# A change to a kernel

A Trainium2 kernel in raw Bass. Each change is traced through the code before it is run; then its result is given, and at the end why.

## The inputs

From the reference program:

~~~python
kernel_name = 'mk_hybrid_d2_jaxref_r8_a70ec0'
~~~

The reference program's inputs, by name, type and shape:

~~~text
L0_attn_a_hidden_states: float32 [8, 256, 256]
L0_attn_a_Wq: float32 [256, 256]
L0_attn_a_Wk: float32 [256, 256]
L0_attn_a_Wv: float32 [256, 256]
L0_attn_a_Wo: float32 [256, 256]
L0_attn_b_Wq: float32 [256, 256]
L0_attn_b_bq: float32 [256]
L0_attn_b_Wk: float32 [256, 256]
L0_attn_b_bk: float32 [256]
L0_attn_b_Wv: float32 [256, 256]
L0_attn_b_bv: float32 [256]
L0_attn_b_Wo: float32 [256, 256]
L0_attn_b_bo: float32 [256]
L0_ffn_weight: float32 [256, 256]
L0_ffn_scale_weight: float32 [256]
L0_ffn_bias: float32 [256]
L1_attn_a_qkv_w: float32 [768, 256]
L1_attn_a_qkv_norm_w: float32 [256]
L1_attn_a_proj_w: float32 [256, 256]
L1_attn_a_proj_norm_w: float32 [256]
L1_attn_a_norm_w: float32 [256]
L1_attn_a_s: float32 [16]
L1_attn_b_Wq: float32 [256, 256]
L1_attn_b_Wk: float32 [256, 256]
L1_attn_b_Wv: float32 [256, 256]
L1_attn_b_Wo: float32 [256, 256]
L1_attn_b_bo: float32 [256]
L1_attn_b_lq1: float32 [8]
L1_attn_b_lq2: float32 [8]
L1_attn_b_lk1: float32 [8]
L1_attn_b_lk2: float32 [8]
L1_ffn_W1: float32 [1024, 256]
L1_ffn_W2: float32 [256, 1024]
L1_ffn_W3: float32 [1024, 256]
~~~

## The kernel

This version passes the check below. Parts that the changes do not touch are left out, as marked.

~~~python
from contextlib import ExitStack
import concourse.bass as bass
from concourse import mybir
F32 = mybir.dt.float32
F32R = mybir.dt.float32r
ALU = mybir.AluOpType
ACT = mybir.ActivationFunctionType
AX = mybir.AxisListType
P = 128
B = 8
S = 256
C = 256
CT = C // P
TT = S // P
HID = 1024
HT = HID // P
# ... lines 17 to 19 left out
ROUND_MAGIC = 1.5 * 2.0 ** 23
F32_MAX = 3.4028234663852886e38
SQRT_MAX = 1.8446742e19
# ... lines 23 to 28 stand in the diff
        self.slots, self.rows, self.groups, self.depth = slots, rows, groups, depth
        self.n_max, self.n_exp, self.n_out, self.scale = n_max, n_exp, n_out, scale
ATTN_A0 = dict(slots=2, rows=64, groups=8, depth=16, n_max=8, n_exp=8, n_out=4, scale=0.25)
RET1 = dict(slots=2, rows=64, groups=8, depth=16, n_max=0, n_exp=8, n_out=4)
ROUNDS = 8
# ... lines 34 to 45 left out
def increments(st):
    n = dict(stats=TT, meanvar=TT, vareps=1, rstd=1, xn=TT, xT=1, xh=1, xl=1, y=1, xres=1)
    if st.name == "ret1":
        n.update(rstd_sq=1, ms2=1, ms2e=1, r2=1, rr=1, xh=CT)
    if st.name in ("ffn0", "attn_b0", "attn_b1"):
        n.update(xbias=1)
    if st.kind == "ffn1":
        n.update(y=0, up=HT // 2, silu=HT // 2, hid=HT // 2, hh=HT // 2, hl=HT // 2, down=HT // 2, xres=TT)
    if st.kind in ("narrow", "wide"):
        n.update(qp=1, kp=1, vp=1, qh=1, ql=1, kh=1, kl=1, vev=1)
        n.update(scoresT=st.n_exp, probs=st.n_exp, pv=st.n_exp, outT=st.n_out, out_tok=st.n_out,
                 normed=st.n_out, aT=1, ah=1, al=1)
        if st.n_max:
            n.update(scores=st.n_max, rowmax=st.n_max, maxT=1, maxh=1, maxl=1, recip=st.n_out)
    if st.kind == "wide":
        n.update(qh=4, ql=4, kh=CT, kl=CT, pv=4)
    if st.kind == "narrow":
        n.update(pv=st.n_out, out_tok=TT, normed=TT, qstore=32, kstore=32, qload=32 * st.slots, kload=32 * st.slots,
                 qload2=32 * st.slots, kload2=32 * st.slots)
        if st.n_max:
# ... lines 66 to 73 stand in the diff
        n.update(ah=CT)
    if st is STAGES[-1]:
        n.update(stored=16)
# ... lines 77 to 81 left out
        self.sem = {k: ctx.enter_context(nc.semaphore(f"s_{k}")) for k in names}
# ... lines 83 to 88 left out
def build(nc, T, out):
    ctx = ExitStack()
    with ctx:
        def sb(name, shape, dt=F32):
            return ctx.enter_context(nc.sbuf_tensor(name, shape, dt))
        def sem(name):
            return ctx.enter_context(nc.semaphore(name))
        sig = Signals(ctx, nc)
        x = sb("x", [P, B, TT * C])
        ident = sb("ident", [P, P])
# ... lines 99 to 102 left out
        with nc.sbuf_tensor("below", [P, 1024], F32), nc.sbuf_tensor("w2_staged", [P, 2, HT, C], F32R) as w2_staged:
            w2_raw = (w2_staged[:, 0], w2_staged[:, 1])
        scratch = sb("scratch", [P, 5120])
        tmpw = scratch[:, 3072:5120]
        W = {}
# ... lines 108 to 111 left out
        with nc.sbuf_tensor("r1_K1", [P, ROUNDS, S], F32R) as r1_K1, nc.sbuf_tensor("r1_V1", [P, TT, 16, 32], F32) as r1_V1, \
                nc.sbuf_tensor("r1_pr2", [P, 1024], F32) as r1_pr2, nc.sbuf_tensor("r1_V2", [P, TT, 16, 32], F32) as r1_V2:
            pass
        with nc.sbuf_tensor("b1_Q", [P, HALVES * GROUP * GROUPS], F32R) as b1_Q:
# ... lines 116 to 123 left out
        with nc.sbuf_tensor("a0_Q2", [P, ROUNDS, S], F32R) as a0_Q2, nc.sbuf_tensor("a0_K1", [P, ROUNDS, S], F32R) as a0_K1, \
                nc.sbuf_tensor("a0_V1", [P, TT, 16, 32], F32) as a0_V1, nc.sbuf_tensor("a0_V2", [P, TT, 16, 32], F32) as a0_V2, \
                nc.sbuf_tensor("a0_pr2", [P, 1024], F32) as a0_pr2, nc.sbuf_tensor("a0_pr3", [P, 1024], F32) as a0_pr3:
            pass
        weights(w1=HID, w3=HID)
        with nc.sbuf_tensor("a0_K2", [P, ROUNDS, S], F32R) as a0_K2, nc.sbuf_tensor("a0_V3", [P, TT, 16, 32], F32) as a0_V3, \
                nc.sbuf_tensor("a0_OS", [P, 3, S], F32) as a0_OS:
            pass
        with nc.sbuf_tensor("mask", [P, 16, S], F32) as mask:
# ... lines 133 to 151 left out
        xn = sb("xn", [P, TT, C])
        xT = (sb("xT_h", [P, CT, S], F32R), sb("xT_l", [P, CT, S], F32R))
# ... lines 154 to 160 stand in the diff
        mx = sb("mx", [P, TT, 32])
# ... lines 162 to 169 stand in the diff
        rec = sb("rec", [P, TT, 8])
        silu_first = sb("silu_first", [P, 1])
        ON = sb("ON", [P, TT, C])
        ON2 = sb("ON2", [P, TT, C])
        sq = sb("sq", [P, TT, C])
# ... lines 175 to 177 left out
        aT = (sb("aT_h", [P, CT, S], F32R), sb("aT_l", [P, CT, S], F32R))
        silu_gate, hidden_f = (q[:].rearrange("p t c -> p (t c)") for q in (ON, ON2))
# ... lines 180 to 188 left out
        OS_rings = {"attn_a0": [OS[:]] + [a0_OS[:, n, :] for n in range(3)],
                    "ret1": [OS[:]] + [scratch[:, 512 + n * S:768 + n * S] for n in range(2)]}
        ON_rings = {"attn_a0": [ON[:]], "ret1": [ON[:], scratch[:, 0:512].rearrange("p (t c) -> p t c", t=TT)]}
# ... lines 192 to 198 stand in the diff
        pa = ctx.enter_context(nc.psum_tensor("pa", [P, 512], F32))
        pb = ctx.enter_context(nc.psum_tensor("pb", [P, 512], F32))
# ... lines 201 to 207 left out
        had_ps, w2_h_done, w2_l_done = sem("had_ps"), sem("w2_h_done"), sem("w2_l_done")
        dve_setup, act_setup, abs_ps, q_scales = sem("dve_setup"), sem("act_setup"), sem("abs_ps"), sem("q_scales")
        abs_in, abs_rows, abs_sum = sem("abs_in"), sem("abs_rows"), sem("abs_sum")
        mask_exp, mask_done, stack_clear = sem("mask_exp"), sem("mask_done"), sem("stack_clear")
# ... lines 212 to 247 left out
            def wait(name, k, alone=apart):
                eng.wait_ge(sig.sem[name], i * per[name] + (base[name] + k))
                if alone:
                    eng.sem_inc(passed, 1)
# ... lines 252 to 259 left out
                eng.wait_ge(sig.sem["xres"], sig.base[s]["xres"])
# ... lines 261 to 272 left out
        def due(g, offset):
            b, r = divmod(g - offset, ROUNDS)
            return [b] if r == 0 and 0 <= b < B else []
# ... lines 276 to 281 left out
            def wait(name, b, k):
                if 0 <= b < B:
                    eng.wait_ge(sig.sem[name], b * per[name] + base[name] + k)
                    if apart:
                        eng.sem_inc(passed, 1)
            return wait
        def joined(q):
            return q.rearrange("p a n -> p (a n)")
# ... lines 290 to 292 left out
        def _(sp):
# ... lines 294 to 315 left out
            for s, st in enumerate(STAGES):
                if st.kind == "narrow":
# ... lines 318 to 320 left out
                    def store(b, low, stored, loaded, parts, dram):
                        wait(low, b, 1)
                        wait(loaded, b - 2, 64)
                        wait(loaded + "2", b - 2, 64)
                        for term in range(2):
                            sp.dma_start(dram[b % 2, :, term].rearrange("u p t -> p u t"), parts[term][:].bitcast(F32))\
                              .then_inc(sig.sem[stored], 16)
# ... lines 328 to 330 left out
                    def load_q(b, half):
                        wait("scoresT", b - len(Qr), 4 * half + 4)
                        wait("scores" if st.n_max else "scoresT", b - 1, 4 * half + 1)
                        wait("qstore", b, 32)
                        arrived = ("qload", "qload2")[half]
                        for u in range(st.slots):
                            r0 = st.rows * u
                            fetch(Qr, b, slice(r0, r0 + 32), half, q_dram[b % 2, u].rearrange("t (d j) n -> (t d) j n", j=ROUNDS), arrived)
                            fetch(Qr, b, slice(r0 + 32, r0 + 48), half, q_dram[b % 2, u, 0].rearrange("(d j) n -> d j n", j=ROUNDS), arrived)
# ... lines 340 to 380 left out
                if st.kind == "tokens":
                    stage_start(sp, s)
                    sp.wait_ge(stack_clear, 2)
                    wait = waits_of(sp, s)
                    Kg = Ks[:].rearrange("p g t -> p (g t)")
                    def store(b, low, stored, loaded, n_loaded, parts, dram):
                        wait(low, b, 1)
                        wait(loaded, b - 2, n_loaded)
                        for term in range(2):
                            for c in range(CT):
                                sp.dma_start(dram[b % 2, term, :, c * P:(c + 1) * P].rearrange("i p g -> p i g"),
                                             parts[term][:, c, :].rearrange("p (i g) -> p i g", i=GROUP).bitcast(F32)).then_inc(sig.sem[stored], 16)
                    def load_q(b):
                        wait("scores", b - 1, TT)
# ... lines 395 to 401 stand in the diff
                    def load_k(b):
                        wait("scores", b - 1, TT)
                        wait("kstore", b, 64)
                        sp.dma_start(Kg[0:32].bitcast(F32), k_groups[b % 2, 0].rearrange("i (d k) g -> (i d) (k g)", d=DEPTH1))\
# ... lines 406 to 429 stand in the diff
                        wait("xres", sig.per[s]["xres"])
                        sp.dma_start(out[i].rearrange("(t p) c -> p t c", p=P), x[:, i, :].rearrange("p (t c) -> p t c", t=TT))\
                          .then_inc(sig.sem["stored"], 16)
                    sp.wait_ge(sig.sem["stored"], sig.total["stored"])
        @block.gpsimd
        def _(pool):
            steps = 0
            def step(ins):
                nonlocal steps
                steps += 1
                ins.then_inc(w_step, 1)
                pool.wait_ge(w_step, steps)
            step(pool.memset(half_pow[:], -0.5))
            def prepare(names):
                for n in names:
# ... lines 445 to 451 left out
                    low = len(W[n]) > 1 and W[n][1]
# ... lines 453 to 462 left out
                    if n == "w2":
                        v = tmpw.rearrange("p (t n) -> p t n", t=HT)
                        h, low = w2_raw
# ... lines 466 to 481 left out
            def cut_mask():
                for h in range(16):
                    pool.wait_ge(mask_exp, h + 1)
                    step(pool.tensor_tensor(mask[:, h, :], mask[:, h, :], caus[:], ALU.mult))
                pool.sem_inc(mask_done, 1)
            def clear_wide():
                for q in (QM[0], QM[1], MT[0][:], MT[1][:]):
                    step(pool.memset(q.bitcast(F32), 0.0))
# ... lines 490 to 495 stand in the diff
                    2: [lambda: prepare(ORDER[5:7]), lambda: prepare(ORDER[7:9]), lambda: prepare(ORDER[9:10]), lambda: prepare(ORDER[10:11]),
                        lambda: prepare(ORDER[11:15]), butterflies, lambda: (cut_mask(), prepare(ORDER[15:]))],
                    5: [clear_blocks]}
            for K in K_rings["attn_a0"]:
                for r in (32, 96):
                    step(pool.memset(K[r:r + 32, :, :].bitcast(F32), 1.0))
                pool.sem_inc(k_ready, 2)
            pool.wait_ge(first_in, 48)
            pool.tensor_scalar(negs[:], negs[:], -1.0, None, ALU.mult).then_inc(negs_done, 1)
            pool.wait_ge(primed, 1)
            for s, st in enumerate(STAGES):
# ... lines 507 to 527 left out
                def norm_scale(b, q, e, r, eps, at):
                    wait, prev = in_stage(pool, s, b)
                    wait(q, 1)
                    pool.tensor_scalar(ssqe[:, at:at + TT], ssq[:, at:at + TT], 1.0 / C, eps, ALU.mult, ALU.add).then_inc(sig.sem[e], 1)
# ... lines 532 to 536 left out
                def token_heads(b):
# ... lines 538 to 543 left out
                    pool.tensor_scalar(ssqe[:], ssq[:], F32_MAX / 16, 1.0 - LAM_INIT, ALU.is_lt, ALU.mult).then_inc(sig.sem["inrange"], 1)
                    wait("inrange", 1)
                    pool.tensor_tensor(hr[:], hr0[:], ssqe[:], ALU.mult).then_inc(sig.sem["hr"], 1)
                    wait("hr", 1)
                    wait("sq", 1)
                    heads = [q[:].rearrange("p t (h d) -> p (t h) d", d=16) for q in (ON, ON2)]
                    pool.tensor_tensor(heads[1], heads[0], hr[:].rearrange("p (h d) -> p h d", d=1).to_broadcast([P, 32, 16]),
# ... lines 551 to 557 stand in the diff
                todo = jobs.get(s, [])
                if st.kind == "narrow":
# ... lines 560 to 570 left out
                                if b in (1, 3):
                                    todo[b // 2]()
# ... lines 573 to 585 stand in the diff
        def evac_out(act, st, wait, prev, o):
            wait("pv", o + 1)
# ... lines 588 to 591 left out
            act.activation(OS[0:65, :], OT[o % 2][0:65, 0:S], ACT.Copy).then_inc(sig.sem["outT"], 1)
        @block.scalar
        def _(act):
# ... lines 595 to 598 left out
            for n in A0:
                act.activation(W[n][0][:], a0_raw[n], ACT.Copy).then_inc(a0_high, 1)
# ... lines 601 to 603 left out
            def narrow(s, st):
# ... lines 605 to 613 left out
                            act.activation(xT[0][:, t, :], pa[:, t * S:(t + 1) * S], ACT.Copy, scale=qkvn[:, t:t + 1]).then_inc(sig.sem["xh"], 1)
                    else:
                        act.activation(joined(xT[0][:]), pa[:], ACT.Copy).then_inc(sig.sem["xh"], 1)
# ... lines 617 to 619 left out
                    act.activation(joined(QT[0][:]), pb[:], ACT.Copy, scale=a).then_inc(sig.sem["qh"], 1)
# ... lines 621 to 623 left out
                    act.activation(joined(KT[0][:]), pa[:], ACT.Copy, scale=a).then_inc(sig.sem["kh"], 1)
# ... lines 625 to 630 left out
                       .then_inc(sig.sem["vev"], 1)
# ... lines 632 to 635 left out
                def probs(b, r):
                    wait("scoresT", b, r + 1)
                    old = b * ROUNDS + r - len(pr)
                    wait("pv", old // ROUNDS, old % ROUNDS // 2 + 1)
                    act.activation(pr[(b * ROUNDS + r) % len(pr)][:], SC[1][:], ACT.Exp, scale=st.scale).then_inc(sig.sem["probs"], 1)
                def out_high(b, o):
                    wait("pv", b, o + 1)
                    n = b * st.n_out + o
                    old = n - len(OSr)
                    wait("out_tok", old // st.n_out, old % st.n_out // 2 + 1)
                    act.activation(OSr[n % len(OSr)], OT[0][:, 0:S], ACT.Copy).then_inc(sig.sem["outT"], 1)
# ... lines 647 to 651 left out
                            act.activation(aT[0][:, t, :], pb[:, t * S:(t + 1) * S], ACT.Copy, scale=projn[:, t:t + 1]).then_inc(sig.sem["ah"], 1)
                    else:
                        act.activation(joined(aT[0][:]), pb[:], ACT.Copy).then_inc(sig.sem["ah"], 1)
                def squares(b, src, at, done):
                    for t in range(TT):
                        ins = act.activation(sq[:, t, :], src[:, t, :], ACT.Square, accum_out=ssq[:, at + t:at + t + 1])
                    ins.then_inc(sig.sem[done], 1)
# ... lines 659 to 702 left out
            def tokens(s, st):
                wait = waits_of(act, s)
                def high(b, out, ps, made, free, n_free, done):
                    wait(made, b, 1)
                    wait(free, b - 1, n_free)
# ... lines 708 to 748 stand in the diff
                if s == 1:
                    act.wait_ge(dve_setup, 2)
                    act.activation(lamp[:, :, 2:3], lamp[:, :, 0:1], ACT.Exp).then_inc(act_setup, 1)
                if st.kind == "ffn1" and s == 5:
                    for t in range(0, HT, 2):
                        act.wait_ge(had_ps, t // 2 + 1)
                        act.activation(W["w2"][0][:, t:t + 2, :].rearrange("p a n -> p (a n)"), OT[t // 2 % 2][:], ACT.Copy)\
                           .then_inc(w2_h_done, 1)
                if st.kind == "wide":
                    act.wait_ge(stack_clear, 1)
                if st.kind == "ffn1":
                    act.activation(silu_first[:], ident[:, 0:1], ACT.Silu)
                if st.kind == "narrow":
# ... lines 762 to 767 stand in the diff
                    act.wait_ge(negs_done, 1)
                fp = front_psum(st)
                def x_high(b):
                    wait, prev = in_stage(act, s, b)
                    wait("xT", 1)
                    prev({"ffn0": "y", "ffn1": "up"}.get(st.kind, "vp"))
                    act.activation(joined(xT[0][:]), fp[0], ACT.Copy).then_inc(sig.sem["xh"], 1)
# ... lines 775 to 822 left out
                            act.activation(prob_bufs[r % 2][:], SC[r % 2][:], ACT.Exp, scale=st.scale).then_inc(sig.sem["probs"], 1)
# ... lines 824 to 830 left out
                        act.activation(joined(aT[0][:]), pa[:], ACT.Copy).then_inc(sig.sem["ah"], 1)
                sequences(act, [x_high, qk_high], back)
        @block.vector
        def _(dve):
# ... lines 835 to 843 left out
            def narrow(s, st):
# ... lines 845 to 883 left out
                        ins.then_inc(sig.sem["xl"], 1)
                    else:
                        dve.tensor_tensor(joined(xT[1][:]), pa[:], joined(xT[0][:]).bitcast(F32), ALU.subtract).then_inc(sig.sem["xl"], 1)
                def low(b, parts, ps, high, done):
                    wait(high, b, 1)
                    dve.scalar_tensor_tensor(out=joined(parts[1][:]), in0=ps[:], scalar=a, in1=joined(parts[0][:]).bitcast(F32),
                                             op0=ALU.mult, op1=ALU.subtract).then_inc(sig.sem[done], 1)
# ... lines 891 to 902 left out
                def masked(b, r):
                    wait("scoresT", b, r + 1)
                    old = b * ROUNDS + r - len(pr)
# ... lines 906 to 909 left out
                    dve.tensor_tensor(to[:, :, 1, P:S], of[:, :, 1, P:S], heads[:, :, 0:P], ALU.mult).then_inc(sig.sem["probs"], 1)
                def heads_out(b, half):
# ... lines 912 to 921 left out
                    dve.reciprocal(rec[:], of[:, :, :, 16]).then_inc(sig.sem["recip"], 1)
# ... lines 923 to 940 left out
                        ins.then_inc(sig.sem["al"], 1)
                    else:
                        dve.tensor_tensor(joined(aT[1][:]), pb[:], joined(aT[0][:]).bitcast(F32), ALU.subtract).then_inc(sig.sem["al"], 1)
# ... lines 944 to 949 left out
                    ins.then_inc(sig.sem["xres"], 1)
# ... lines 951 to 999 left out
            def tokens(s, st):
# ... lines 1001 to 1008 left out
                def normalise(b):
                    wait("rstd", b, 1)
                    wait("xT", b - 1, 1)
                    for t in range(TT):
                        dve.tensor_scalar(xn[:, t, :], x[:, b, t * C:(t + 1) * C], mean_var[:, t, 0:1], rstd[:, t:t + 1],
                                          ALU.subtract, ALU.mult).then_inc(sig.sem["xn"], 1)
                def low(b, out, ps, high, done):
                    wait(high, b, 1)
                    dve.tensor_tensor(joined(out[1][:]), ps[:], joined(out[0][:]).bitcast(F32), ALU.subtract).then_inc(sig.sem[done], 1)
# ... lines 1018 to 1021 left out
                def less_maximum(b, h):
                    wait("scores", b, h + 1)
                    wait("part", b - 1, h + 1)
                    dve.tensor_scalar(prob_bufs[h][:], SC[h][:], F32_MAX, -F32_MAX, ALU.min, ALU.max).then_inc(sig.sem["clamped"], 1)
                    wait("clamped", b, h + 1)
                    dve.tensor_reduce(tok_max[:], view(h), AX.X, ALU.max).then_inc(sig.sem["smax"], 1)
                    wait("smax", b, h + 1)
                    dve.tensor_tensor(view(h), view(h), spread(tok_max[:], P, HALVES), ALU.subtract).then_inc(sig.sem["less"], 1)
                def weights_of(b, h):
                    wait("probs", b, h + 1)
                    dve.tensor_reduce(weight_sum[:, h, :], view(h), AX.X, ALU.add).then_inc(sig.sem["psum"], 1)
                    wait("psum", b, h + 1)
                    dve.reciprocal(weight_sum[:, h, :], weight_sum[:, h, :]).then_inc(sig.sem["recip"], 1)
# ... lines 1035 to 1058 stand in the diff
                def residual(b):
                    wait("y", b, 1)
                    wait("xbias", b, 1)
# ... lines 1062 to 1089 stand in the diff
                ret = st.name == "ret1"
                if s == 1:
# ... lines 1092 to 1096 left out
                    dve.tensor_tensor(lprod, lamv[:, 0:4:2, :], lamv[:, 1:4:2, :], ALU.mult).then_inc(dve_setup, 1)
# ... lines 1098 to 1108 left out
                    dve.tensor_tensor(half_sum[:], ident[:, 0:64], ident[:, 64:128], ALU.add).then_inc(dve_setup, 1)
# ... lines 1110 to 1153 left out
                    dve.tensor_tensor(joined(xT[1][:]), fp[0], joined(xT[0][:]).bitcast(F32), ALU.subtract).then_inc(sig.sem["xl"], 1)
# ... lines 1155 to 1161 left out
                                                 op0=ALU.add, op1=ALU.subtract).then_inc(sig.sem["ql"], 1)
# ... lines 1163 to 1165 left out
                                                 in1=KT[0][:, t, :].bitcast(F32), op0=ALU.add, op1=ALU.subtract).then_inc(sig.sem["kl"], 1)
# ... lines 1167 to 1173 left out
                    ins.then_inc(sig.sem["vev"], 1)
# ... lines 1175 to 1185 left out
                def heads_out(wait, prev, o):
                    wait("out_tok", o + 1)
                    ps = (pb, pa)[o % 2]
                    if o == 0:
                        prev("aT")
                    else:
                        wait("normed", o)
                    pv_ = ps[:, 0:TT * 65].rearrange("p (t c) -> p t c", t=TT)
                    dve.reciprocal(rec[:, :, 0:1], pv_[:, :, 64:65]).then_inc(sig.sem["recip"], 1)
                    wait("recip", o + 1)
                    for t in range(TT):
                        ins = dve.tensor_scalar(ON[:, t, 64 * o:64 * o + 64], pv_[:, t, 0:64], rec[:, t, 0:1], None, ALU.mult)
                    ins.then_inc(sig.sem["normed"], 1)
# ... lines 1199 to 1234 left out
                        dve.tensor_tensor(joined(aT[1][:]), pa[:], joined(aT[0][:]).bitcast(F32), ALU.subtract).then_inc(sig.sem["al"], 1)
# ... lines 1236 to 1243 left out
                            dve.tensor_tensor(xt, xt, ps[:, 0:C].rearrange("p (a c) -> p a c", a=1), ALU.add).then_inc(sig.sem["xres"], 1)
# ... lines 1245 to 1247 left out
                        dve.tensor_tensor(xt, xt, yv, ALU.add).then_inc(sig.sem["xres"], 1)
# ... lines 1249 to 1255 left out
        def _(pe):
            def narrow(s, st, turn, channels_out, tokens_out, w):
# ... lines 1258 to 1261 left out
                def x_turned(b):
                    wait("xn", b, TT)
                    wait("kl", b - 1, 1)
                    if not ret:
                        wait("xres", b - 6, 1)
                    turn(xn, pa, "xT")
                def q_out(b):
                    wait("xl", b, 1)
                    wait("vev", b - 1, 1)
                    wait("al", b - 5, 1)
                    channels_out(pb, wq, "qp")
                def k_out(b):
                    wait("xl", b, 1)
                    if ret:
                        wait("normed", b - 3, TT)
                    channels_out(pa, wk, "kp")
# ... lines 1278 to 1284 left out
                def scores(b, r):
                    loaded(b, r)
                    if r == 0:
                        wait("rowmax", b - 1, ROUNDS)
                    else:
                        wait("rowmax", b, r)
                    k, t = divmod(r, 2)
                    for g in (2 * k, 2 * k + 1):
                        for u in range(2):
                            rows = slice(64 * u, 64 * u + TERMS)
                            ins = pe.matmul(SC[0][:, 512 * u + S * (g % 2):512 * u + S * (g % 2) + S], Qr[b % len(Qr)][rows, g, t * P:(t + 1) * P],
                                            Kr[b % len(Kr)][rows, g, :], start=True, stop=True)
                    ins.then_inc(sig.sem["scores"], 1)
# ... lines 1298 to 1322 left out
                def attend(b, o):
                    if o == 0:
                        wait("vev", b, 1)
                        wait("outT", b - 1, st.n_out)
                    else:
                        wait("outT", b, o)
                    wait("probs", b, 2 * o + 2)
                    for kt in range(TT):
                        t0 = P * kt if ret else 0
                        for n in range(4):
                            r, u = 2 * o + n // 2, n % 2
                            p = pr[(b * ROUNDS + r) % len(pr)][:].rearrange("p (u k t) -> p u k t", u=2, k=TT)
                            ins = pe.matmul(OT[0][32 * n:32 * n + 32, t0:S], Vr[b % len(Vr)][:, kt, 2 * r + u, :], p[:, u, kt, t0:S],
                                            start=kt == 0, stop=kt == 1, tile_position=(0, 32 * n), skip_group_check=True)
                    ins.then_inc(sig.sem["pv"], 1)
                def to_tokens(b, half):
# ... lines 1339 to 1420 left out
            def tokens(s, st, turn, channels_out, tokens_out, w):
                wait = waits_of(pe, s)
                wq, wk, wv, wo = w
                Qg = b1_Q[:].rearrange("p (n g) -> p n g", g=GROUPS)
                Kg = Ks[:].rearrange("p a t -> p (a t)").rearrange("p (k g) -> p k g", g=GROUPS)
                pe.wait_ge(dve_setup, 7)
                def x_turned(b):
                    wait("xn", b, TT)
                    wait("kl", b - 1, 1)
                    turn(xn, pa, "xT")
# ... lines 1431 to 1443 stand in the diff
                        wait("qload", b, 16 * 3 * GROUP)
                        wait("kload", b, 32)
                    wait("clamped", b - 1, h + 1)
                    for n in range(HALVES):
                        g = HALVES * h + n
                        ins = pe.matmul(SC[h][:, 32 * n:32 * n + 32], b1_rows(Qg, g), b1_rows(Kg, g), start=True, stop=True)
# ... lines 1450 to 1508 stand in the diff
            for s, st in enumerate(STAGES):
                stage_start(pe, s)
                split_done(pe, st.name)
                if s == 1:
                    pe.wait_ge(abs_rows, 4)
                    pe.matmul(pb[:, 0:4], ones[:], absum[:], start=True, stop=True).then_inc(abs_ps, 1)
# ... lines 1515 to 1517 left out
                if st.name == "ffn1" and s == 5:
                    for t in range(0, HT, 2):
                        if t >= 4:
                            pe.wait_ge(w2_l_done, t // 2 - 1)
# ... lines 1522 to 1525 left out
                    pe.wait_ge(w2_l_done, HT // 2)
# ... lines 1527 to 1550 left out
                def x_turned(b):
                    wait, prev = in_stage(pe, s, b)
                    wait("xn", TT)
                    if st.kind in ("ffn0", "ffn1"):
                        prev("xl")
                    turn(xn, fp[0], "xT")
# ... lines 1557 to 1566 left out
                def scores(b, r):
                    wait, prev = in_stage(pe, s, b)
                    if r >= 2:
                        wait("rowmax", r - 1)
                    for n in range(4):
                        dst, t = SC[r % 2][:, n * S:(n + 1) * S], r
                        ins = three(pe, dst, [q[:, n, t * P:(t + 1) * P] for q in QM], [q[:, n // 2, :] for q in KT], True, True)
                    ins.then_inc(sig.sem["scores"], 1)
# ... lines 1575 to 1592 left out
                def back(i, ahead):
# ... lines 1594 to 1626 left out
                    if st.kind == "wide":
# ... lines 1628 to 1633 left out
                        def attend(r):
                            wait("probs", r + 1)
                            p = prob_bufs[r % 2][:].rearrange("p (k h t) -> p k h t", k=TT, h=2)
                            for u in range(2):
                                o = 2 * r + u
                                if o >= 2:
                                    wait("outT", o - 1)
                                for kt in range(TT):
                                    ins = pe.matmul(OT[o % 2][0:65, 0:S], Vw[:, kt, o, :], p[:, kt, u, :], start=kt == 0, stop=kt == 1)
                                ins.then_inc(sig.sem["pv"], 1)
                        def to_tokens(o):
                            wait("outT", o + 1)
                            if o >= 2:
                                wait("normed", o - 1)
                            for t in range(TT):
                                ins = pe.transpose((pb, pa)[o % 2][:, t * 65:(t + 1) * 65], OS[0:65, t * P:(t + 1) * P], ident[0:65, 0:65])
                            ins.then_inc(sig.sem["out_tok"], 1)
# ... lines 1651 to 1727 left out
~~~

## The check

Each version is built for the chip and then run in the instruction-level simulator with its race detector on. The run must end, and the outputs must be finite and agree with the reference within bounds. A version can fail by a data race, a semaphore race, a deadlock, NaN or inf, wrong values, a read of memory that it has not written, or a refusal by the build. The simulator fills memory that was never written with NaN and refuses most reads of bytes that still belong to an earlier tile. The race detector takes semaphore waits and drains, with what follows from them, as order. Queue order serves between TensorE's matmuls and transposes, except in the row-tile case below; on another engine it does not order a compute instruction's write after an earlier compute instruction's read, whatever the distance. It also counts as data races, when nothing orders them, two engines on one PSUM bank and 32-partition quadrant, reads included; two matmuls from different row tiles of one tiling mode into one bank and quadrant; and two Pool instructions in which different Q7 cores both read or both write the same 16 partitions, the cores being counted from each operand's start partition. A wait on an engine's compute instruction covers its earlier compute instructions. Most reads of SBUF or PSUM bytes last written under another tensor's name are refused, padding included.

## Change 1, to the kernel above

~~~diff
--- before.py
+++ after.py
@@ -23,6 +23,7 @@
 HALVES, DEPTH1 = 32, 8
 GROUP = 4
 GROUPS = S // GROUP
+BLOCKS = 8
 class Stage:
     def __init__(self, name, kind, slots=0, rows=0, groups=0, depth=0, n_max=0, n_exp=0, n_out=0, scale=1.0):
         self.name, self.kind = name, kind
@@ -66,8 +67,8 @@
             n.update(recip=TT, maxrows=32 * st.slots)
     if st.kind == "tokens":
         n.update(qp=1, kp=1, vp=1, qh=1, ql=1, kh=1, kl=1, vev=1, qstore=64, kstore=64, qload=16 * 3 * GROUP, kload=32)
-        n.update(scores=TT, clamped=TT, smax=TT, less=TT, probs=TT, psum=TT, recip=TT, lamrec=TT, part=TT, dsum=TT, dev=TT,
-                 dstore=16, dload=16 * GROUP, prod=8, summed=8, outT=1, aT=1, ah=1, al=1,
+        n.update(scores=TT, clamped=TT, smax=TT, less=TT, probs=TT, psum=TT, recip=TT, lamrec=TT, part=TT, dT=TT, dTe=TT,
+                 vstore=16, vload=16 * BLOCKS, pv=TT, outT=TT, ostore=16, oload=16 * GROUP, aT=1, ah=1, al=1,
                  clip=1, sq=1, ssq=1, ssqe=1, hpow=1, inrange=1, hr=1, hn=1)
     if st.name == "ret1":
         n.update(n1=1, n2=1, sq1=1, sq2=1, e1=1, e2=1, rn1=1, rn2=1)
@@ -154,7 +155,8 @@
         QT = (sb("QT_h", [P, CT, S], F32R), sb("QT_l", [P, CT, S], F32R))
         KT = (sb("KT_h", [P, CT, S], F32R), sb("KT_l", [P, CT, S], F32R))
         V = sb("V", [P, TT, 16, 32])
-        with nc.sbuf_tensor("b1_dsum", [P, 2, GROUPS * 16], F32) as b1_dsum, nc.sbuf_tensor("b1_V", [P, 4, TT, C], F32) as b1_V:
+        with nc.sbuf_tensor("b1_O", [P, GROUPS * 16], F32) as b1_O, nc.sbuf_tensor("b1_V", [P, 2, TT, C], F32) as b1_V, \
+                nc.sbuf_tensor("b1_DT", [P, BLOCKS, 64], F32) as b1_DT:
             pass
         Qs = sb("Qs", [P, 8 * 2 * S], F32R)
         Ks = sb("Ks", [P, 8, S], F32R)
@@ -162,8 +164,8 @@
         MT = (sb("MT_h", [P, S], F32R), sb("MT_l", [P, S], F32R))
         prob_bufs = [sb(f"pr{i}", [P, TT * 512]) for i in range(2)]
         OS = sb("OS", [P, S])
-        prods = [scratch[:, 1024 * n:1024 * n + 1024] for n in range(4)]
-        b1_D = [scratch[:, 4096 + 512 * n:4608 + 512 * n].rearrange("p (t a b) -> p t a b", t=TT, a=16) for n in range(2)]
+        b1_VB = scratch[:, 0:4096].rearrange("p (q e d) -> p q e d", e=BLOCKS, d=16)
+        o_row = (0, 32, 64, 112)
         b1_P = V[:].rearrange("p a h d -> p (a h d)").rearrange("p (g b) -> p g b", g=GROUPS)
         tok_max, weight_sum = sb("m1", [P, HALVES]), sb("r1", [P, TT, HALVES])
         half_scale, half_sum = sb("half_scale", [P, 1]), sb("half_sum", [P, 64])
@@ -192,7 +194,8 @@
         q_dram = nc.dram_tensor("q_stack", [2, 2, 2, P, S], F32, kind="Internal").ap()
         k_dram = nc.dram_tensor("k_stack", [2, 2, 2, P, S], F32, kind="Internal").ap()
         q_groups = nc.dram_tensor("q_groups", [2, 2, GROUP, C, GROUPS], F32, kind="Internal").ap()
-        d_groups = nc.dram_tensor("d_groups", [2, 64, GROUPS * 16], F32, kind="Internal").ap()
+        o_groups = nc.dram_tensor("o_groups", [2, P, GROUPS * 16], F32, kind="Internal").ap()
+        v_tokens = nc.dram_tensor("v_tokens", [2, S, C], F32, kind="Internal").ap()
         k_groups = nc.dram_tensor("k_groups", [2, 2, GROUP, C, GROUPS], F32, kind="Internal").ap()
         SC = [ctx.enter_context(nc.psum_tensor(f"SC{i}", [P, 1024], F32)) for i in range(2)]
         OT = [ctx.enter_context(nc.psum_tensor(f"OT{i}", [P, 512], F32)) for i in range(2)]
@@ -395,7 +398,7 @@
                         wait("qstore", b, 64)
                         blocks = b1_Q[:].rearrange("p (h i n) -> p h i n", h=2, i=GROUP)
                         for t3, term in enumerate((0, 1, 0)):
-                            for i in range(GROUP):
+                            for i in (0, 1):
                                 r = 32 * t3 + DEPTH1 * i
                                 sp.dma_start(blocks[r:r + DEPTH1, :, i, :].bitcast(F32),
                                              q_groups[b % 2, term, i].rearrange("(d h a) g -> d h (a g)", d=DEPTH1, h=2)).then_inc(sig.sem["qload"], 16)
@@ -406,24 +409,43 @@
                           .then_inc(sig.sem["kload"], 16)
                         sp.dma_start(Kg[32:96].bitcast(F32), k_groups[b % 2].rearrange("t i (d k) g -> (t i d) (k g)", d=DEPTH1))\
                           .then_inc(sig.sem["kload"], 16)
-                    def to_tokens(b):
-                        wait("dev", b, TT)
-                        wait("prod", b - 2, 8)
-                        sp.dma_start(d_groups[b % 2], b1_dsum[0:64, b % 2, :]).then_inc(sig.sem["dstore"], 16)
-                        wait("dstore", b, 16)
+                    def store_v(b):
+                        wait("vev", b, 1)
+                        wait("vload", b - 2, 16 * BLOCKS)
+                        sp.dma_start(v_tokens[b % 2].rearrange("(t p) c -> p t c", p=P), b1_V[:, b % 2]).then_inc(sig.sem["vstore"], 16)
+                    def load_v(b):
+                        wait("vstore", b, 16)
+                        wait("pv", b - 1, TT)
+                        for e in range(BLOCKS):
+                            sp.dma_start(b1_VB[16 * e:16 * e + 16, :, e, :],
+                                         v_tokens[b % 2].rearrange("(q e) (b d) -> e b q d", e=BLOCKS, d=16)[e]).then_inc(sig.sem["vload"], 16)
+                    def store_out(b):
+                        wait("outT", b, TT)
+                        wait("oload", b - 2, 16 * GROUP)
+                        sp.dma_start(o_groups[b % 2], b1_O[:]).then_inc(sig.sem["ostore"], 16)
+                    def load_out(b):
+                        wait("ostore", b, 16)
+                        wait("hn", b - 1, 1)
                         for i in range(GROUP):
                             r = 64 * (i % 2)
-                            sp.dma_start(b1_D[b % 2][r:r + 64, i // 2, :, :],
-                                         d_groups[b % 2, 16 * i:16 * i + 16].rearrange("a (g b) -> g a b", g=GROUPS)).then_inc(sig.sem["dload"], 16)
+                            sp.dma_start(ON[r:r + 64, i // 2, :].rearrange("g (a d) -> g a d", d=16),
+                                         o_groups[b % 2, o_row[i]:o_row[i] + 16].rearrange("a (g d) -> g a d", d=16)).then_inc(sig.sem["oload"], 16)
                     for g in BAND:
-                        for b in due(g, 5):
-                            to_tokens(b)
-                        for b in due(g, -17):
-                            store(b, "ql", "qstore", "qload", 16 * 3 * GROUP, QT, q_groups)
-                        for b in due(g, -13):
-                            store(b, "kl", "kstore", "kload", 32, KT, k_groups)
+                        for b in due(g, -7):
                             load_q(b)
                             load_k(b)
+                        for b in due(g, 9):
+                            store_out(b)
+                        for b in due(g, 1):
+                            load_v(b)
+                        for b in due(g, 11):
+                            load_out(b)
+                        for b in due(g, -11):
+                            store(b, "ql", "qstore", "qload", 16 * 3 * GROUP, QT, q_groups)
+                        for b in due(g, -10):
+                            store(b, "kl", "kstore", "kload", 32, KT, k_groups)
+                        for b in due(g, -9):
+                            store_v(b)
                 if s == len(STAGES) - 1:
                     for i in range(B):
                         wait, prev = in_stage(sp, s, i)
@@ -490,6 +512,8 @@
                 pool.sem_inc(stack_clear, 1)
             def clear_blocks():
                 step(pool.memset(b1_Q[:].bitcast(F32), 0.0))
+                pool.wait_ge(w2_l_done, HT // 2)
+                step(pool.memset(scratch[:, 0:4096], 0.0))
                 pool.sem_inc(stack_clear, 1)
             jobs = {0: [lambda: prepare(ORDER[0:3]), lambda: prepare(ORDER[3:5])],
                     1: [clear_wide],
@@ -551,7 +575,7 @@
                                        ALU.mult).then_inc(sig.sem["hn"], 1)
                 def clipped(b):
                     wait, prev = in_stage(pool, s, b)
-                    wait("outT", 1)
+                    wait("oload", 16 * GROUP)
                     prev("aT")
                     flat, out_of = (q[:].rearrange("p t c -> p (t c)") for q in (ON, ON2))
                     pool.tensor_scalar(out_of, flat, SQRT_MAX, -SQRT_MAX, ALU.min, ALU.max).then_inc(sig.sem["clip"], 1)
@@ -573,13 +597,13 @@
                     continue
                 if st.kind == "tokens":
                     for g in BAND:
-                        for b in due(g, 16):
+                        for b in due(g, 12):
                             clipped(b)
-                        for b in due(g, 18):
+                        for b in due(g, 13):
                             token_heads(b)
-                        for b in due(g, -23):
+                        for b in due(g, -15):
                             rstd_of(b)
-                        for b in due(g, -19):
+                        for b in due(g, -14):
                             row_bias(b)
                     continue
                 sequences(pool, [rstd_of], back, range(1, len(todo) + 1), lambda n: todo[n]())
@@ -708,41 +732,53 @@
                     act.activation(joined(out[0][:]), ps[:], ACT.Copy).then_inc(sig.sem[done], 1)
                 def v_out(b):
                     wait("vp", b, 1)
-                    wait("prod", b - 4, 8)
-                    act.activation(joined(b1_V[:, b % 4]), pb[:], ACT.Copy).then_inc(sig.sem["vev"], 1)
+                    wait("vstore", b - 2, 16)
+                    act.activation(joined(b1_V[:, b % 2]), pb[:], ACT.Copy).then_inc(sig.sem["vev"], 1)
                 def probs(b, h):
                     wait("less", b, h + 1)
                     act.activation(prob_bufs[h][:], prob_bufs[h][:], ACT.Exp, scale=st.scale).then_inc(sig.sem["probs"], 1)
-                def differences(b, h):
-                    wait("dsum", b, h + 1)
-                    wait("dstore", b - 2, 16)
-                    act.activation(b1_dsum[0:64, b % 2, 512 * h:512 * h + 512], OT[1][0:64, :], ACT.Copy).then_inc(sig.sem["dev"], 1)
-                def heads_out(b):
-                    wait("summed", b, 8)
-                    wait("hn", b - 1, 1)
-                    act.activation(joined(ON[:]), OT[0][:], ACT.Copy).then_inc(sig.sem["outT"], 1)
+                def turned(b, h):
+                    wait("dT", b, h + 1)
+                    wait("pv", b - 1, h + 1)
+                    act.activation(b1_DT[:, 4 * h:4 * h + 4, :].rearrange("p n a -> p (n a)"), OT[1][:, 256 * h:256 * h + 256], ACT.Copy)\
+                       .then_inc(sig.sem["dTe"], 1)
+                def heads_out(b, h):
+                    wait("pv", b, h + 1)
+                    wait("ostore", b - 1, 16)
+                    act.activation(b1_O[:, 512 * h:512 * h + 512], OT[h][:], ACT.Copy).then_inc(sig.sem["outT"], 1)
+                def load_q(b):
+                    wait("scores", b - 1, TT)
+                    wait("qstore", b, 64)
+                    blocks = b1_Q[:].rearrange("p (h i n) -> p h i n", h=2, i=GROUP)
+                    for t3, term in enumerate((0, 1, 0)):
+                        for i in (2, 3):
+                            r = 32 * t3 + DEPTH1 * i
+                            act.dma_start(blocks[r:r + DEPTH1, :, i, :].bitcast(F32),
+                                          q_groups[b % 2, term, i].rearrange("(d h a) g -> d h (a g)", d=DEPTH1, h=2)).then_inc(sig.sem["qload"], 16)
                 def squares(b):
                     wait("clip", b, 1)
                     act.activation(joined(sq[:]), joined(ON2[:]), ACT.Square, scale=1.0 / 4).then_inc(sig.sem["sq"], 1)
                 for g in BAND:
+                    for b in due(g, -7):
+                        load_q(b)
                     for h in range(TT):
-                        for b in due(g, h):
+                        for b in due(g, 7 + h):
+                            heads_out(b, h)
+                        for b in due(g, 1 + h):
                             probs(b, h)
-                        for b in due(g, 3 + h):
-                            differences(b, h)
-                    for b in due(g, 16):
-                        heads_out(b)
+                        for b in due(g, 5 + h):
+                            turned(b, h)
+                    for b in due(g, 12):
+                        squares(b)
                     for b in due(g, 17):
-                        squares(b)
-                    for b in due(g, 22):
                         high(b, aT, OT[1], "aT", "y", 1, "ah")
-                    for b in due(g, -18):
+                    for b in due(g, -13):
                         high(b, xT, pa, "xT", "vp", 1, "xh")
-                    for b in due(g, -17):
+                    for b in due(g, -12):
                         high(b, QT, pb, "qp", "qstore", 64, "qh")
-                    for b in due(g, -15):
+                    for b in due(g, -11):
                         high(b, KT, pa, "kp", "kstore", 64, "kh")
-                    for b in due(g, -12):
+                    for b in due(g, -10):
                         v_out(b)
             for s, st in enumerate(STAGES):
                 stage_start(act, s)
@@ -762,6 +798,7 @@
                     narrow(s, st)
                     continue
                 if st.kind == "tokens":
+                    act.wait_ge(stack_clear, 2)
                     tokens(s, st)
                     continue
                 if s == 1:
@@ -1035,24 +1072,12 @@
                     wait("recip", b, h + 1)
                     dve.tensor_scalar(weight_sum[:, h, :], weight_sum[:, h, :], half_scale[:, 0:1], None, ALU.mult).then_inc(sig.sem["lamrec"], 1)
                     wait("lamrec", b, h + 1)
-                    wait("dsum", b - 1, h + 1)
+                    wait("dT", b - 1, h + 1)
                     for u in range(2):
                         rows = slice(64 * u, 64 * u + 64)
                         ins = dve.tensor_tensor(b1_P[rows, 32 * h:32 * h + 32, :], view(h)[rows, :, 16 * u:16 * u + 16],
                                                 spread(weight_sum[rows, h, :], 64, 16), ALU.mult)
                     ins.then_inc(sig.sem["part"], 1)
-                def value_products(b, n0):
-                    if n0 == 0:
-                        wait("dload", b, 16 * GROUP)
-                        wait("vev", b, 1)
-                    for n in (n0, n0 + 1):
-                        t, u = divmod(n, 4)
-                        old = 8 * b + n - len(prods)
-                        wait("summed", old // 8, old % 8 + 1)
-                        dve.tensor_tensor(prods[n % len(prods)].rearrange("p (h a d) -> p h a d", h=4, a=16),
-                                          b1_D[b % 2][:, t, :, 4 * u:4 * u + 4].rearrange("p a (h o) -> p h a o", o=1).to_broadcast([P, 4, 16, 16]),
-                                          b1_V[:, b % 4, t, 64 * u:64 * u + 64].rearrange("p (h o d) -> p h o d", h=4, o=1)
-                                          .to_broadcast([P, 4, 16, 16]), ALU.mult).then_inc(sig.sem["prod"], 1)
                 def square_sums(b):
                     wait("sq", b, 1)
                     dve.tensor_reduce(ssq[:], sq[:].rearrange("p t (h d) -> p (t h) d", d=16), AX.X, ALU.add).then_inc(sig.sem["ssq"], 1)
@@ -1062,28 +1087,25 @@
                     dve.tensor_tensor(x[:, b, :], x[:, b, :], pb[:], ALU.add).then_inc(sig.sem["xres"], 1)
                 for g in BAND:
                     for h in range(TT):
-                        for b in due(g, h):
+                        for b in due(g, 1 + h):
                             less_maximum(b, h)
-                        for b in due(g, 2 + h):
+                        for b in due(g, 3 + h):
                             weights_of(b, h)
-                    for n in range(4):
-                        for b in due(g, 12 + n):
-                            value_products(b, 2 * n)
-                    for b in due(g, 18):
+                    for b in due(g, 13):
                         square_sums(b)
-                    for b in due(g, 23):
+                    for b in due(g, 17):
                         low(b, aT, OT[1], "ah", "al")
-                    for b in due(g, 26):
+                    for b in due(g, -13):
+                        low(b, xT, pa, "xh", "xl")
+                    for b in due(g, -12):
+                        low(b, QT, pb, "qh", "ql")
+                    for b in due(g, -11):
+                        low(b, KT, pa, "kh", "kl")
+                    for b in due(g, 19):
                         residual(b)
-                    for b in due(g, -18):
-                        low(b, xT, pa, "xh", "xl")
-                    for b in due(g, -17):
-                        low(b, QT, pb, "qh", "ql")
-                    for b in due(g, -13):
-                        low(b, KT, pa, "kh", "kl")
-                    for b in due(g, -23):
+                    for b in due(g, -15):
                         stats(b)
-                    for b in due(g, -19):
+                    for b in due(g, -14):
                         normalise(b)
             for s, st in enumerate(STAGES):
                 stage_start(dve, s)
@@ -1431,13 +1453,13 @@
                 def q_out(b):
                     wait("xl", b, 1)
                     wait("vev", b - 1, 1)
+                    wait("xres", b - 4, 1)
                     channels_out(pb, wq, "qp")
                 def k_out(b):
                     wait("xl", b, 1)
                     channels_out(pa, wk, "kp")
                 def v_out(b):
                     wait("ql", b, 1)
-                    wait("xres", b - 5, 1)
                     tokens_out(pb, xT, wv, "vp")
                 def scores(b, h):
                     if h == 0:
@@ -1450,59 +1472,61 @@
                     ins.then_inc(sig.sem["scores"], 1)
                 def b1_rows(q, g):
                     return q[0:96, :, g]
-                def differences(b, h):
+                def turned(b, h):
                     wait("part", b, h + 1)
-                    if h:
-                        wait("dev", b, 1)
-                    else:
-                        wait("al", b - 3, 1)
-                        wait("dev", b - 1, TT)
-                    pe.matmul(OT[1][0:64, :], half_sum[:], b1_P[:, 32 * h:32 * h + 32, :].rearrange("p g b -> p (g b)"),
-                              start=True, stop=True).then_inc(sig.sem["dsum"], 1)
-                def sums(b, n0):
-                    if n0 == 0:
-                        wait("outT", b - 1, 1)
-                    for n in (n0, n0 + 1):
-                        t, u = divmod(n, 4)
-                        wait("prod", b, n + 1)
-                        for h in range(4):
-                            ins = pe.matmul(OT[0][:, t * C:(t + 1) * C], ident[:], prods[n % len(prods)][:, h * C:(h + 1) * C],
-                                            start=u == 0 and h == 0, stop=u == 3 and h == 3)
-                        ins.then_inc(sig.sem["summed"], 1)
+                    if h == 0:
+                        wait("al", b - 2, 1)
+                        wait("outT", b - 1, TT)
+                    for n in range(4 * h, 4 * h + 4):
+                        ins = pe.matmul(OT[1][:, 64 * n:64 * n + 64], b1_P[:, 8 * n:8 * n + 8, :].rearrange("p g b -> p (g b)"), half_sum[:],
+                                        start=True, stop=True)
+                    ins.then_inc(sig.sem["dT"], 1)
+                def attend(b, h):
+                    if h == 0:
+                        wait("vload", b, 16 * BLOCKS)
+                    wait("outT", b - 1, h + 1)
+                    wait("dTe", b, 1 + h)
+                    for n in range(4):
+                        for i in range(GROUP):
+                            a0 = 16 * min(i, 2)
+                            ins = pe.matmul(OT[h][32 * i:32 * i + 32, P * n:P * n + P], b1_DT[:, 4 * h + n, a0:a0 + 32],
+                                            b1_VB[:, 8 * i + 4 * h + n].rearrange("p e d -> p (e d)"), start=True, stop=True,
+                                            tile_position=(0, 32 * i), skip_group_check=True)
+                    ins.then_inc(sig.sem["pv"], 1)
                 def a_turned(b):
                     wait("hn", b, 1)
-                    wait("dev", b + 2, TT)
-                    wait("dev", b + 1, TT)
-                    wait("dev", b, TT)
+                    wait("outT", b + 1, TT)
                     wait("al", b - 1, 1)
                     turn(ON2, OT[1], "aT")
                 def y_out(b):
                     wait("al", b, 1)
-                    wait("ql", b + 5, 1)
-                    wait("vev", b + 4, 1)
-                    wait("xres", b - 1, 1)
+                    wait("vev", b + 3, 1)
                     tokens_out(pb, aT, wo, "y")
                 for g in BAND:
-                    for b in due(g, -18):
-                        x_turned(b)
-                    for b in due(g, -17):
-                        q_out(b)
-                    for b in due(g, -15):
-                        k_out(b)
-                    for b in due(g, 22):
+                    for b in due(g, 8):
+                        attend(b, 1)
+                    for b in due(g, 0):
+                        scores(b, 0)
+                    for b in due(g, 1):
+                        scores(b, 1)
+                    for b in due(g, 17):
                         a_turned(b)
-                    for b in due(g, 24):
+                    for b in due(g, 18):
                         y_out(b)
                     for b in due(g, -13):
+                        x_turned(b)
+                    for b in due(g, -12):
+                        q_out(b)
+                    for b in due(g, 5):
+                        turned(b, 0)
+                    for b in due(g, -11):
+                        k_out(b)
+                    for b in due(g, 6):
+                        turned(b, 1)
+                    for b in due(g, -10):
                         v_out(b)
-                    for h in range(TT):
-                        for b in due(g, h - 7):
-                            scores(b, h)
-                        for b in due(g, 3 + h):
-                            differences(b, h)
-                    for n in range(4):
-                        for b in due(g, 12 + n):
-                            sums(b, 2 * n)
+                    for b in due(g, 7):
+                        attend(b, 0)
             pe.wait_ge(primed, 1)
             pe.wait_ge(first_in, 48)
             pe.wait_ge(ones_done, 2 + len(V_rings["attn_a0"]))
~~~

### Trace

1. Hunks in order.
- `BLOCKS = 8` is new.
- Counts: `dsum, dev, dstore, dload, prod, summed` go. `dT, dTe, vstore, vload, pv, outT=TT, ostore, oload` arrive.
- SBUF: `b1_dsum` and the four-deep `b1_V` give way to `b1_O`, a two-deep `b1_V` and `b1_DT`. `prods` and `b1_D` become `b1_VB` on `scratch[:, 0:4096]`.
- DRAM: `d_groups` goes; `o_groups` and `v_tokens` come.
- SP: `load_q` keeps i = 0, 1. `store_v`, `load_v`, `store_out` and `load_out` are new, with new offsets.
- Pool: `clear_blocks` also clears scratch. `clipped` waits for `oload`. Offsets move.
- ACT: `differences` becomes `turned`, `heads_out` gets a half, ACT issues half of `load_q`, and it waits for `stack_clear` 2.
- DVE: `value_products` is removed, `dsum` becomes `dT`, offsets move.
- PE: `differences` and `sums` become `turned` and `attend`. Waits on `dev` go, `q_out` gains an `xres` wait, and the order changes.

2. Space. `b1_O` holds 1024 fp32, `b1_V` 2·2·256 = 1024, `b1_DT` 8·64 = 512: 2560 in all. The old pair took 2048 + 2048 = 4096, the length of `Qs`, which is allocated over them. The footprint shrinks.

3. Is the arithmetic of the new product right? `turned` with n = 0 takes `b1_P[:, 0:8, :]` as stationary, 128 columns (g, b), and `half_sum` [128, 64] as moving. The result is [128, 64] with partition 16e + b and column 16i + a. `b1_VB` has 4096/128 = 32 values of q. `load_v` puts token 8q + e, channel 16b + d at partition 16e + b, column (q, e, d). For i = 2, h = 1, n = 3, q = 16 + 4 + 3 = 23 gives tokens 184..191, which are 64·2 + 8·7 + e. That matches group g = 56 + e.

4. Are the rows picked right? `a0 = 16 * min(i, 2)` gives 0, 16, 32, 32. The output starts 0, 32, 64, 96 carry head rows 0..15 at 0, 32, 64, and for i = 3 rows 48..63 sit at 96 + 16 = 112. `o_row = (0, 32, 64, 112)` agrees. Column 512h + 128n + 16e + d equals 16g + d, which `"a (g d) -> g a d"` undoes. Values are consistent.

5. Zeros in `b1_VB`: the off-diagonal blocks come from `step(pool.memset(scratch[:, 0:4096], 0.0))`, then `stack_clear`. SP waits for 2 before any `load_v`. The `w2_l_done` wait precedes the memset, covering `w2_staged`, which lies under `scratch` from column 1024 up. Other scratch users of stage 5 lie in omitted lines.

6. Counts. `qload` is 16·3·4 = 192: SP gives 6·16 and ACT 6·16. Both engines wait for `scores` of b-1, and PE waited there for the full `qload` of b-1, so batches do not mix. `vload` 8·16, `oload` 4·16, `vstore` 16 and `ostore` 16 match their loops.

7. Does the new order deadlock? With round k, PE runs at 8k `attend(k-1,1)`, `scores(k,0)`; at +1 `scores(k,1)`, `a_turned(k-2)`; +2 `y_out(k-2)`; +3 `x_turned(k+2)`; +4 `q_out(k+2)`; +5 `turned(k,0)`, `k_out(k+2)`; +6 `turned(k,1)`, `v_out(k+2)`; +7 `attend(k,0)`. ACT runs at 8k `heads_out(k-1,1)`; +1 `load_q(k+1)`, `probs(k,0)`; +5 `turned(k,0)`; +6 `turned(k,1)`; +7 `heads_out(k,0)`. `load_q(k+1)` needs `scores(k,1)`, which needs `clamped(k-1,2)`, from an earlier round. `a_turned(k-2)` needs `hn(k-2)`: `load_out` at 8k-5, `clipped` and `squares` at 8k-4, `token_heads` at 8k-3. `q_out(k+2)` needs `xres(k-2)`, DVE at +3, after `y_out(k-2)` at +2. `store_v(k+2)` needs `vload(k)`, issued at +1. No visible cycle appears.

8. Who shares bank `OT[1]`? It is `[P, 512]` F32, 2 KiB, one bank. PE writes it in `turned`, `attend(·,1)` and `a_turned`. ACT reads it in `turned`, `heads_out(·,1)` and `high(aT)`, DVE in `low(aT)`.
- Before `turned(k,0)`: `wait("al", b - 2, 1)` and `wait("outT", b - 1, TT)` close the older readers.
- Before `attend(k,1)`: `wait("dTe", b, 1 + h)` is `dTe` 2, so both ACT copies are done.
- Before `a_turned(k-2)`: `wait("outT", b + 1, TT)` closes the reader of k-1.

9. What stands before `turned(k,1)`? It writes `OT[1][:, 256:512]` on all 128 partitions. ACT's `turned(k,0)` reads `OT[1][:, 0:256]` of the same bank after `wait("dT", b, h + 1)`. In PE's `turned` with h = 1 only `wait("part", b, h + 1)` runs; the `if h == 0:` branch is skipped. The old code had `if h: wait("dev", b, 1)` at this point, and no `dTe` wait replaces it.

10. Could another wait order that read? Take b = 0. PE issues `turned(0,0)` at g = 5, then `k_out(2)`, which waits only for `xl` of batch 2, then `turned(0,1)` at g = 6. `part(0,2)` is made by DVE at g = 4, from `probs(0,1)` at ACT g = 2. `xl(2)` is made at g = 3 from `xh(2)`, ACT g = 3. ACT's read is at g = 5, later than both, so neither implies it. At b = 7 `k_out` is absent and even less stands between. All rounds have this gap.

11. Is it a fault by the rules? "PSUM — Partial Sum Buffer" in the Trainium skill states that different engines on one bank and 32-partition quadrant collide, disjoint columns included. All four quadrants are touched by both. `dT` 1 releases ACT's read while PE may write the other half, and nothing orders the two.

12. Remaining places. `attend` puts its four matmuls of one n in column tiles of the same 128-row tile, each with `start=True` and no accumulation, so clearing bits is harmless. `b1_DT` reuse is held by `wait("pv", b - 1, h + 1)`, `b1_O` by `ostore`, `b1_V` by `vstore` of b-2. `ON` is held by `wait("hn", b - 1, 1)`.

13. Weighing. Layout, counts and order hold up on the printed lines. The unordered pair of step 9 exists on every schedule and in the first batch, ahead of any output comparison. The forecast is a data race as a PSUM bank conflict on `OT[1]`, between the `turned(b, 1)` matmuls and ACT's copy of half 0.

Verdict before the run: it fails with a data race (chance of passing: 5 in 100).

### Result

The version failed with a data race.

~~~text
PsumBankConflict: PSUM bank conflict (core 0): Activation READ(OT1) and the earlier PE WRITE(OT1) both use PSUM bank 5, partitions 0-31, and nothing orders them: the earlier instruction is PE instruction #4932 and engine Activation is only synchronized with PE instructions through #4917.
Prior Instruction I-13141 :  PE Matmult out=[dt.float32@OT1_set+384:[[512, 128], [1, 64]]] in=[dt.float32@half_sum_set:[[64, 128], [1, 64]], dt.float32@V_set+768:[[1024, 128], [1, 128]]] start_tensor_calc=True stop_tensor_calc=True tile_size=(128, 128) tile_position=(0, 0) 
Current Instruction I-3933 : ACT Activation wait:S[s_dT]>=2 out=[dt.float32@b1_DT_set:[[512, 128], [1, 256]]] in=[dt.float32@OT1_set:[[512, 128], [1, 256]], 0, 1, 0] func=ActivationFunctionType.Copy  update:S[s_dTe]++1
~~~

## Trying a fix

Step 9: PE #4932 writes `OT1_set+384`, n = 6 of `turned(0, 1)`; ACT, synchronised through #4917, reads columns 0..255. A `dTe` wait must separate them. Also, `store_v(b + 1)` precedes `load_v(b)`; as a precaution, a wait before each store orders the stores.

~~~diff
--- before.py
+++ after.py
@@ -413,4 +413,5 @@
                         wait("vev", b, 1)
                         wait("vload", b - 2, 16 * BLOCKS)
+                        wait("vstore", b - 1, 16)
                         sp.dma_start(v_tokens[b % 2].rearrange("(t p) c -> p t c", p=P), b1_V[:, b % 2]).then_inc(sig.sem["vstore"], 16)
                     def load_v(b):
@@ -1478,4 +1479,6 @@
                         wait("al", b - 2, 1)
                         wait("outT", b - 1, TT)
+                    else:
+                        wait("dTe", b, 1)
                     for n in range(4 * h, 4 * h + 4):
                         ins = pe.matmul(OT[1][:, 64 * n:64 * n + 64], b1_P[:, 8 * n:8 * n + 8, :].rearrange("p g b -> p (g b)"), half_sum[:],
~~~

PE starts half 1 only after ACT has copied half 0; ACT reaches that copy at g = 5 and needs only `dT` 1 and `pv` of the previous batch, both issued earlier, so no cycle arises. The `vstore` wait needs only the previous store and leaves every count unchanged. Space is untouched. What remains is a hidden fault in the new product, such as the scratch clear against left-out users or a reused bank. Chance of passing: 82 in 100.

The patched version passed the check.

The pass confirms that the bank conflict is gone and that the new waits complete without deadlock; the patched version was not run on a chip. The `dTe` wait cures the race and gives up the overlap of `turned(b, 1)` on PE with ACT's copy of half 0. No message named a hazard behind the `vstore` wait; it gives up having the first two V stores in flight together.

## Why change 1 failed

The rule is in the Trainium skill's "PSUM — Partial Sum Buffer": two engines may not be on one bank and 32-partition quadrant at once, different columns and reads included. Before the change, `wait("dev", b, 1)` kept PE's second half behind ACT's read of the first.

A chip would be exposed too: when the two overlap in time, the page gives `PSUM_COLLISION` and mostly wrong data for the reader. Whether they overlap there was not run.

The trace in hindsight. The forecast was right. Step 9 decided it, by asking what replaced `wait("dev", b, 1)` before the second half; step 10 ruled out an indirect order and step 11 gave the rule.

The simulator pass of the patched version settles the open doubts of steps 3 to 7 there: values, zero blocks, counts and deadlock. Step 5 left the other scratch users to omitted lines. The message agrees with step 13's "in the first batch": a half 0 copy waits for 2b + base + 1, and with `S[s_dT]>=2` that leaves b = 0 and a base of 1, if the base, which is not printed, is not negative.

Steps 6 and 12 took `vstore` by its count alone and did not ask whether two stores can be in flight on it. From the printed offsets the first two can: `store_v(1)` is issued before `load_v(0)`. From b = 1 on, `store_v(b + 1)` first waits for the `vload` of b-1, whose loads SP issued after `store_v(b)`. No run shows a fault there.

To carry over. When one PSUM bank is filled in two parts by PE and drained in two parts by another engine, and both use the same 32-partition quadrant, check that the second fill and the first drain are ordered, one after the other, even where the columns are disjoint. Where a change renames such a handshake, look for the successor of each removed wait.
